# A change to a kernel

A Trainium2 kernel in Tile for eight cores. Each change is traced through the code before it is run; then its result is given, and at the end why.

## The inputs

From the reference program:

~~~python
kernel_name = 'mk_seq_preln_d1_jaxref_r4_c894bc'
~~~

The reference program's inputs, by name, type and shape, before any split over the cores:

~~~text
L0_attn_x: bfloat16 [4, 2048, 256]
L0_attn_wq: bfloat16 [256, 256]
L0_attn_bq: bfloat16 [256]
L0_attn_wk: bfloat16 [256, 256]
L0_attn_bk: bfloat16 [256]
L0_attn_wv: bfloat16 [256, 256]
L0_attn_bv: bfloat16 [256]
L0_attn_wo: bfloat16 [256, 256]
L0_attn_bo: bfloat16 [256]
L0_ffn_Wg: bfloat16 [8, 256, 256]
L0_ffn_Wu: bfloat16 [8, 256, 256]
L0_ffn_Wd: bfloat16 [8, 256, 256]
L0_ffn_Wr: bfloat16 [256, 8]
L0_ffn_temperature: bfloat16 [1]
~~~

## The kernel

This version passes the check below.

~~~python
from concourse import bass, mybir
F32 = mybir.dt.float32
BF16 = mybir.dt.bfloat16
I32 = mybir.dt.int32
ALU = mybir.AluOpType
ACTF = mybir.ActivationFunctionType
ENG = mybir.EngineType
GOLDEN_CENTER = 0.36787944117144233
GOLDEN_LOWER = 0.5 - 0.28768207245178085
GOLDEN_UPPER = 0.5
def input_shard_spec():
    return {"L0_attn_x": (("core_a", "core_b"), None, None)}
MANUAL = {ENG.PE, ENG.DVE, ENG.Activation, ENG.Pool}
class Kern:
    CHUNKS = ((0, 256), (256, 256), (512, 256), (768, 128), (896, 128))
    SAFE = (1e-30, 1e25)
    WARM = 10
    KEEP = 1100
    SPILL = 5
    ROOM = 2
    LAG = 2
    def __init__(self, tc, ins, outs):
        self.tc, self.nc = tc, tc.nc
        self.ins, self.out = ins, outs[0]
        self.qa, self.qb, self.due = [], [], []
        self.cols, self.room = 0, 0
        self.post_exp, self.shifted = [], False
        self.late, self.tiny, self.qd, self.scalers, self.downs = [], [], [], [], 0
    def setup(self):
        nc, tc, ins = self.nc, self.tc, self.ins
        cp = self.const
        x = ins["L0_attn_x"]
        g = nc.gpsimd
        self.pid = nc.partition_id()
        self.par = self.pid % 2
        def load(name, shape, src, eng=None):
            t = cp.tile(shape, BF16, name=name)
            (eng or nc.sync).dma_start(out=t[:], in_=src)
            return t
        w2 = lambda n: ins["L0_attn_" + n][:, :].rearrange("(k p) n -> p k n", p=128)
        row = lambda n: ins["L0_attn_" + n][:].rearrange("(o n) -> o n", o=1)
        xin = lambda c: x[0, 512 * c:512 * (c + 1), :].rearrange("(j p) d -> p j d", p=128)
        xs0 = cp.tile([128, 4, 256], BF16, name="x0")
        for h, e in ((0, nc.sync), (1, nc.scalar)):
            e.dma_start(out=xs0[:, 2 * h:2 * h + 2, :], in_=xin(0)[:, 2 * h:2 * h + 2, :])
        self.x_sb = [xs0]
        self.wraw, self.brow = {}, {}
        self.wraw["wk"] = load("wk", [128, 2, 256], w2("wk"), nc.scalar)
        self.wraw["wq"] = load("wq", [128, 2, 256], w2("wq"), nc.sync)
        self.brow["bk"] = load("bk", [1, 256], row("bk"))
        self.brow["bq"] = load("bq", [1, 256], row("bq"))
        self.wraw["wv"] = load("wv", [128, 2, 256], w2("wv"), nc.sync)
        self.brow["bv"] = load("bv", [1, 256], row("bv"))
        for c in (1, 2, 3):
            self.x_sb.append(load(f"x{c}", [128, 4, 256], xin(c)))
        self.bob = load("bob", [128, 256], ins["L0_attn_bo"][:].partition_broadcast(128))
        self.tb = load("tb", [128, 1], ins["L0_ffn_temperature"][:].partition_broadcast(128))
        self.xo = cp.tile([128, 8, 256], BF16, name="xo")
        for i in range(8):
            nc.sync.dma_start(out=self.xo[:, i, :], in_=x[0, bass.ds(self.par + 256 * i, 128, step=2), :])
        self.wo = load("wo", [128, 2, 256], w2("wo"))
        self.wr = load("wr", [128, 2, 8], ins["L0_ffn_Wr"][:, :].rearrange("(k p) n -> p k n", p=128))
        self.wg = cp.tile([128, 8, 2, 256], BF16, name="wg")
        self.wu = cp.tile([128, 8, 2, 256], BF16, name="wu")
        self.wd = cp.tile([128, 8, 2, 256], BF16, name="wd")
        for e2 in range(4):
            for t, n in ((self.wg, "Wg"), (self.wu, "Wu"), (self.wd, "Wd")):
                nc.sync.dma_start(out=t[:, 2 * e2:2 * e2 + 2, :, :],
                                  in_=ins["L0_ffn_" + n][2 * e2:2 * e2 + 2, :, :].rearrange("e (k p) n -> p e k n", p=128))
        self.ident = cp.tile([128, 128], BF16, name="ident")
        g.memset(self.ident[:], 1.0)
        g.affine_select(out=self.ident[:], in_=self.ident[:], compare_op=ALU.is_equal, fill=0.0,
                        base=0, pattern=[[-1, 128]], channel_multiplier=1)
        self.good = cp.tile([128, 16], F32, name="good")
        nc.vector.memset(self.good[:], 1.0)
        self.ones = cp.tile([128, 1], BF16, name="ones")
        nc.vector.memset(self.ones[:], 1.0)
        self.mhalf = cp.tile([128, 4], F32, name="mhalf")
        g.memset(self.mhalf[:], -0.5)
        self.onerow = cp.tile([1, 128], BF16, name="onerow")
        nc.vector.memset(self.onerow[:], 1.0)
        one = cp.tile([1, 1], BF16, name="one")
        nc.vector.memset(one[:], 1.0)
        z = self.zero = cp.tile([128, 512], BF16, name="zero")
        nc.vector.memset(z[:].bitcast(I32), 0)
        w = self.psd.tile([128, 2, 256], F32, name="pd")
        for _ in range(self.WARM):
            self.mm(w[:].rearrange("p a b -> p (a b)"), self.ident[:], z[:], True, True)
        act = cp.tile([1, 1], F32, name="act")
        nc.scalar.activation(out=act[:], in_=one[:], func=ACTF.Exp)
        pt = self.ps.tile([128, 512], F32, name="pbias", tag="gu")
        for m, n in enumerate(("bk", "bq")):
            for q in range(2):
                nc.tensor.matmul(pt[:, 2 * m + q:2 * m + q + 1], self.brow[n][:, 128 * q:128 * (q + 1)], one[:], start=True, stop=True)
        bs = cp.tile([128, 4], F32, name="bs")
        nc.scalar.copy(bs[:], pt[:, 0:4])
        self.bias = {"bk": bs[:, 0:2], "bq": bs[:, 2:4]}
        ip = cp.tile([128, 1], I32, name="ip")
        g.iota(ip[:], pattern=[[0, 1]], base=0, channel_multiplier=1)
        nc.vector.tensor_scalar(out=ip[:], in0=ip[:], scalar1=16, scalar2=None, op0=ALU.bitwise_and)
        self.half = cp.tile([128, 2], F32, name="half")
        nc.vector.tensor_copy(self.half[:, 0:1], ip[:])
        nc.vector.tensor_scalar(out=self.half[:, 1:2], in0=self.half[:, 0:1], scalar1=8.0, scalar2=None, op0=ALU.is_ge)
        nc.vector.tensor_scalar(out=self.half[:, 0:1], in0=self.half[:, 0:1], scalar1=8.0, scalar2=None, op0=ALU.is_lt)
    def init_v(self, c):
        self.nc.gpsimd.memset(self.V[c][:].bitcast(I32)[:, :, :, 8:16], 0x3F803F80)
    def setup_mask(self):
        nc, cp = self.nc, self.const
        g = nc.gpsimd
        it = cp.tile([128, 64], I32, name="it")
        g.iota(it[:], pattern=[[2, 64]], base=0, channel_multiplier=-1)
        two = cp.tile([128, 2], F32, name="two")
        g.memset(two[:, 0:1], 0.0)
        g.memset(two[:, 1:2], 1.0)
        parf = cp.tile([128, 1], F32, name="parf")
        g.tensor_copy(parf[:], two[:, bass.ds(nc.gpsimd.partition_id() % 2, 1)])
        itf = cp.tile([128, 64], F32, name="itf")
        g.tensor_copy(itf[:], it[:])
        self.mask = cp.tile([128, 1, 1, 64], BF16, name="mask")
        g.tensor_scalar(out=self.mask[:, 0, 0, :], in0=itf[:], scalar1=parf[:, 0:1], scalar2=0.0, op0=ALU.add, op1=ALU.is_ge)
    def check(self, rc):
        v, good = self.nc.vector, self.good
        self.tiny.append(lambda: v.scalar_tensor_tensor(out=good[:], in0=rc, scalar=self.SAFE[0], in1=good[:], op0=ALU.is_ge, op1=ALU.mult))
        self.tiny.append(lambda: v.scalar_tensor_tensor(out=good[:], in0=rc, scalar=self.SAFE[1], in1=good[:], op0=ALU.is_le, op1=ALU.mult))
    def fold_bias(self):
        nc, cp = self.nc, self.const
        pb = self.ps.tile([128, 2, 128], F32, name="pb", tag="gu")
        for k in range(2):
            self.mm(pb[:, k, :], self.brow["bv"][:, 128 * k:128 * (k + 1)], self.onerow[:], True, True)
        bv = cp.tile([128, 2, 128], BF16, name="bvc")
        nc.vector.tensor_copy(bv[:], pb[:])
        po = self.ps.tile([128, 256], F32, name="po", tag="gu")
        for k in range(2):
            self.mm(po[:], bv[:, k, :], self.wo[:, k, :], k == 0, k == 1)
        self.bob2 = cp.tile([128, 256], F32, name="bob2")
        nc.vector.tensor_tensor(out=self.bob2[:], in0=po[:], in1=self.bob[:], op=ALU.add)
    def bias_xo(self, i):
        self.nc.gpsimd.tensor_add(self.xo[:, i, :], self.xo[:, i, :], self.bob2[:])
    def setup3(self):
        nc, cp = self.nc, self.const
        tf = cp.tile([128, 1], F32, name="tf")
        tb = self.tb
        nc.vector.tensor_copy(tf[:], tb[:])
        self.tinv = cp.tile([128, 1], F32, name="tinv")
        nc.vector.reciprocal(self.tinv[:], tf[:])
        nc.vector.tensor_scalar(out=self.tinv[:], in0=self.tinv[:], scalar1=0.5, scalar2=None, op0=ALU.mult)
    def ln_stats(self, src, n, name):
        nc, wp = self.nc, self.small
        st = wp.tile([128, n, 6], F32, name=name + "st")
        mv = wp.tile([128, n, 2], F32, name=name + "mv")
        for j in range(n):
            nc.vector.bn_stats(out=st[:, j, :], in_=src(j))
        for j in range(n):
            nc.vector.bn_aggr(out=mv[:, j, :], in_=st[:, j, :])
        v = wp.tile([128, n], F32, name=name + "v")
        nc.gpsimd.tensor_scalar(out=v[:], in0=mv[:, :, 1], scalar1=1.0, scalar2=1e-5, op0=ALU.mult, op1=ALU.add)
        r = wp.tile([128, n], F32, name=name + "r")
        nc.gpsimd.tensor_tensor(out=r[:], in0=v[:], in1=self.mhalf[:, 0:n], op=ALU.pow)
        return mv, r
    def mm(self, out, lhsT, rhs, start, stop, **kw):
        m = lhsT.shape[-1]
        w = m if self.tail else 32
        for r in range(0, m, w):
            self.nc.tensor.matmul(out[r:r + w], lhsT[:, r:r + w], rhs, start=start, stop=stop, **kw)
        self.cols += rhs.free_size()
    def tr(self, out, in_):
        m = in_.shape[-1]
        w = m if self.tail else 32
        for r in range(0, m, w):
            self.nc.tensor.transpose(out[r:r + w], in_[:, r:r + w], self.ident[:])
        self.cols += 128
    def ln_apply(self, src, dst, mv, r, n):
        for j in range(n):
            self.nc.vector.tensor_scalar(out=dst[:, j, :], in0=src(j), scalar1=mv[:, j, 0:1], scalar2=r[:, j:j + 1],
                                         op0=ALU.subtract, op1=ALU.mult)
    def proj0(self):
        nc = self.nc
        x = self.x_sb[0]
        xn = self.work.tile([128, 4, 256], BF16, name="xn")
        st = [self.ln_stats(lambda j: x[:, 2 * h + j, :], 2, "l1") for h in range(2)]
        pts = [self.ps.tile([128, 2, 256], BF16, name="ptr", tag="gu") for h in range(2)]
        for h in range(2):
            mv, r = st[h]
            self.ln_apply(lambda j: x[:, 2 * h + j, :], xn[:, 2 * h:2 * h + 2], mv, r, 2)
            for t in range(2):
                for k in range(2):
                    self.tr(pts[h][:, k, 128 * t:128 * (t + 1)], xn[:, 2 * h + t, 128 * k:128 * (k + 1)])
        self.xn_tiles(0)
        nc.scalar.copy(self.xnT[0][:, :, 0:256], pts[0][:])
        nc.vector.tensor_copy(self.xnT[0][:, :, 256:512], pts[1][:])
        nc.vector.tensor_copy(self.xnTo[0][:], self.xnT[0][:, :, bass.ds(self.par, 256, step=2)])
        self.k_piece(0, 0)()
        self.q_piece(0, 0)()
    @staticmethod
    def head(g, r):
        return 8 * (g // 2) + 2 * r + g % 2
    def k_piece(self, c, m):
        nc = self.nc
        def f():
            pk = self.ps.tile([128, 512], F32, name="pk", tag="gu")
            for k in range(2):
                self.mm(pk, self.wraw["wk"][:, k, 128 * m:128 * (m + 1)], self.xnT[c][:, k, :], k == 0, k == 1)
            if c < 2:
                nc.scalar.activation(out=self.KT[m][c][:], in_=pk[:], func=ACTF.Identity, bias=self.bias["bk"][:, m:m + 1], scale=1.0)
            else:
                nc.vector.tensor_scalar(out=self.KT[m][c][:], in0=pk[:], scalar1=self.bias["bk"][:, m:m + 1], scalar2=None, op0=ALU.add)
        return f
    def q_piece(self, c, m):
        nc = self.nc
        def f():
            pq = self.ps.tile([128, 256], F32, name="pq", tag="gu")
            for k in range(2):
                self.mm(pq, self.wraw["wq"][:, k, 128 * m:128 * (m + 1)], self.xnTo[c][:, k, :], k == 0, k == 1)
            for e in range(2):
                nc.vector.tensor_scalar(out=self.QT[2 * m + e][c][:], in0=pq[:], scalar1=self.bias["bq"][:, m:m + 1],
                                        scalar2=self.half[:, e:e + 1], op0=ALU.add, op1=ALU.mult)
        return f
    def xn_tiles(self, c):
        self.xnT[c] = self.xtp.tile([128, 2, 512], BF16, name="xnT")
        self.xnTo[c] = self.xtp.tile([128, 2, 256], BF16, name="xnTo")
    def v_pieces(self, c):
        nc = self.nc
        def p_v(h):
            def f():
                pv = self.ps.tile([128, 2, 256], F32, name="pv", tag="gu")
                for jj in range(2):
                    j = 2 * h + jj
                    for k in range(2):
                        self.mm(pv[:, jj, :], self.xnT[c][:, k, 128 * j:128 * (j + 1)], self.wraw["wv"][:, k, :], k == 0, k == 1)
                (nc.scalar.copy if c < 2 else nc.vector.tensor_copy)(self.V[c][:, 2 * h:2 * h + 2, :, 0:16], pv[:].rearrange("p j (h i) -> p j h i", i=16))
            return f
        return [p_v(0), p_v(1)]
    def ln_pieces(self, c):
        x = self.x_sb[c]
        st = {}
        def p_st():
            st["mv"], st["r"] = self.ln_stats(lambda j: x[:, j, :], 4, "l1")
        def p_ln():
            self.xn[c] = self.work.tile([128, 4, 256], BF16, name="xn")
            self.ln_apply(lambda j: x[:, j, :], self.xn[c], st["mv"], st["r"], 4)
        return p_st, p_ln
    def tr_piece(self, c):
        nc = self.nc
        def f():
            xn = self.xn[c]
            self.xn_tiles(c)
            pt = self.ps.tile([128, 2, 512], BF16, name="ptr", tag="gu")
            for j in range(4):
                for k in range(2):
                    self.tr(pt[:, k, 128 * j:128 * (j + 1)], xn[:, j, 128 * k:128 * (k + 1)])
            nc.vector.tensor_copy(self.xnT[c][:], pt[:])
            nc.vector.tensor_copy(self.xnTo[c][:], self.xnT[c][:, :, bass.ds(self.par, 256, step=2)])
        return f
    def pairs(self, c):
        q0, n = self.CHUNKS[c]
        d = q0 // 64
        full = lambda js, col: [(j, 0, n, col + n * i) for i, j in enumerate(js)]
        if n == 256:
            res = [([(d + 3, 192, 64, 0), (d, 0, 256, 64)], 320, ((0, 2),)),
                   ([(d + 1, 64, 64, 0), (d + 2, 128, 128, 64), (d + 1, 128, 128, 192)], 320, ((0, 2),))]
            res[0] = (res[0][0][::-1],) + res[0][1:]
            rest = [(j, j + 1) for j in range(0, d, 2)]
        else:
            x = 2 if d % 4 == 2 else 1
            js = list(range(d))
            tail, js = js[d - x:], js[:d - x]
            res = [([(d, 0, 128, 64), (d + 1, 64, 64, 0)] + full(tail, 192), 192 + n * x, ((0, 2),))]
            rest, m = [], -(-len(js) // 4)
            for i in range(m):
                k = -(-len(js) // (m - i))
                rest.append(js[:k])
                js = js[k:]
        rest = [(full(js, 0), n * len(js), ()) for js in rest]
        return rest + res if c < len(self.CHUNKS) - 1 else res + rest
    def later(self, n, f, g=0):
        self.due.append([n, f, g])
    def run_due(self):
        now, wait = [], []
        for d in self.due:
            d[0] -= 1
            if d[0] <= 0 and (d[2] <= self.room or self.tail):
                self.room -= d[2]
                now.append(d[1])
            else:
                wait.append(d)
        self.due = wait
        for f in now:
            f()
    def attn(self):
        nc = self.nc
        self.tail = False
        seq = []
        for c, (q0, nq) in enumerate(self.CHUNKS):
            for g in range(4):
                ps = self.pairs(c)
                done = 0
                tot = sum(len(p[0]) for p in ps)
                for n, (blks, w, masks) in enumerate(ps):
                    seq.append(dict(c=c, g=g, blks=blks, w=w, masks=masks, first=done, tot=tot, last=(n == len(ps) - 1), start=(n == 0), P={}))
                    done += len(blks)
        N = len(seq)
        left = {c: sum(1 for s in seq if s["c"] == c) for c in range(len(self.CHUNKS))}
        O = None
        self.Osb = {}
        credit = 0.0
        c0 = -1
        self.qk(seq[0], 0)()
        for n in range(N + self.LAG):
            if n < N:
                self.qk(seq[n], 1)()
                if n == 0 and not self.shifted:
                    for f in self.v_pieces(0):
                        f()
            self.pop_tiny(2)
            ex = self.qk(seq[n + 1], 0) if n + 1 < N else None
            self.cols, self.room = 0, self.ROOM
            if n < N:
                c = seq[n]["c"]
                rem = left[c]
                if c != c0:
                    c0 = c
                    self.start_chunk(c, n)
                todo = len(self.qa) + self.downs
                credit = min(3.0, credit + todo / (rem + (self.SPILL if n + rem < N else 0))) if todo else 0.0
                held = sum(d[2] for d in self.due if d[0] <= 1) + sum(g for m, f, g in self.qb if m <= n)
                if self.qa and credit >= 1 and self.qa[0][0] and held < self.room:
                    self.qa.pop(0)[1]()
                    credit -= 1
                    self.room -= 1
            if ex:
                ex()
            while self.post_exp:
                self.post_exp.pop(0)()
            if n >= self.LAG:
                a = seq[n - self.LAG]
                if a["start"]:
                    O = self.pso.tile([128, 512], F32, name="O")
                self.av(a, O)
                if a["last"]:
                    nq = self.CHUNKS[a["c"]][1]
                    ob = self.osb.tile([128, 256], BF16, name="Osb")
                    nc.vector.tensor_copy(ob[:, 0:nq], O[:, 0:nq])
                    self.Osb[a["g"]] = ob
                    if a["g"] == 3:
                        self.post(a["c"], dict(self.Osb))
            self.pop_tiny(2)
            if n < N:
                self.run_due()
                while self.qb and self.qb[0][0] <= n:
                    m, f, g = self.qb.pop(0)
                    self.room -= g
                    f()
                    self.pop_tiny(1)
                while credit >= 1:
                    if self.qa and not self.qa[0][0] and self.room > 0:
                        self.qa.pop(0)[1]()
                        self.room -= 1
                    elif self.qd:
                        self.qd.pop(0)()
                        self.downs -= 1
                    else:
                        break
                    credit -= 1
                self.run_scale()
                left[c] -= 1
                if self.LAG <= n < N - 2 and not a["last"]:
                    while self.cols < self.KEEP * seq[n]["w"] / 512:
                        self.mm(O[:, 256:512], self.ident[:], self.zero[:, 0:256], False, False, skip_group_check=True)
            self.flush_late()
        self.tail, self.fin, self.fill = True, None, 768
        while not self.fin or self.downs:
            self.cols = 0
            self.run_due()
            if self.qa:
                self.qa.pop(0)[1]()
            if self.qd:
                self.qd.pop(0)()
                self.downs -= 1
            self.run_scale()
            self.flush_late()
            if not self.fin:
                self.pop_tiny(99)
                while self.cols < self.fill:
                    self.mm(O[:, 256:512], self.ident[:], self.zero[:, 0:256], False, False, skip_group_check=True)
        self.fin()
        while self.due:
            self.run_due()
    def run_scale(self):
        if self.scalers and self.scalers[0]():
            self.scalers.pop(0)
    def pop_tiny(self, k):
        for _ in range(k):
            if self.tiny:
                self.tiny.pop(0)()
    def flush_late(self):
        while self.late:
            self.late.pop(0)()
            self.pop_tiny(1)
    def start_chunk(self, c, n):
        if self.shifted or c > 3:
            return
        K, Q = self.k_piece, self.q_piece
        when = ((None, None, None, 0, 1, 0, 2, 3, 5), (0, 1, 2, 4, 5, 6, 8, 11, 13), (0, 1, 2, 5, 7, 8, 10, 16, 19), (0, 0, 1, 4, 5))[c]
        todo = [K(c, 0)] + self.v_pieces(c) + [K(c, 1), Q(c, 1)]
        if c < 3:
            todo += list(self.ln_pieces(c + 1)) + [self.tr_piece(c + 1), Q(c + 1, 0)]
        self.qb += sorted([(n + w, f, int(i not in (5, 6))) for i, (w, f) in enumerate(zip(when, todo)) if w is not None], key=lambda t: t[0])
        if c == 0:
            self.qb.append((n + 6, self.fold_bias, 2))
    def qk(self, s, u):
        nc = self.nc
        g, w = s["g"], s["w"]
        q0, nq = self.CHUNKS[s["c"]]
        qt, qs = q0 // 256, q0 % 256
        S = self.pss.tile([128, 2, 512], F32, name="S")
        P = self.pp.tile([128, 2, 512], BF16, name="P")
        for (j, qo, k, col) in s["blks"]:
            for b in range(2):
                r = 2 * u + b
                nc.tensor.matmul(S[:, b, col:col + k], self.KT[g // 2][j // 4][32 * r:32 * r + 32, 128 * (j % 4):128 * (j % 4 + 1)],
                                 self.QT[g][qt][32 * r:32 * r + 32, qs + qo:qs + qo + k], start=True, stop=not self.shifted)
                if self.shifted:
                    nc.tensor.matmul(S[:, b, col:col + k], self.ko[32 * r:32 * r + 32, :],
                                     self.QM[g][qt][32 * r:32 * r + 32, qs + qo:qs + qo + k], start=False, stop=True)
        s["P"][u] = P
        def ex():
            nc.scalar.activation(out=P[:, :, 0:w], in_=S[:, :, 0:w], func=ACTF.Exp, scale=0.25)
            for col, m in s["masks"]:
                v = P[:, :, col:col + 64 * m].rearrange("p b (m t) -> p b m t", t=64)
                (nc.vector if s["c"] == 0 and u else nc.gpsimd).tensor_mul(v, v, self.mask[:].to_broadcast([128, 2, m, 64]))
        return ex
    def av(self, s, O):
        nc = self.nc
        g = s["g"]
        nq = self.CHUNKS[s["c"]][1]
        for i, (j, qo, k, col) in enumerate(s["blks"]):
            for r in range(4):
                nc.tensor.matmul(O[32 * r:32 * r + 32, qo:qo + k], self.V[j // 4][:, j % 4, self.head(g, r), :], s["P"][r // 2][:, r % 2, col:col + k],
                                 start=(s["first"] + i == 0), stop=(s["first"] + i == s["tot"] - 1))
    def post(self, c, Osb):
        nc = self.nc
        q0, nq = self.CHUNKS[c]
        T = nq // 128
        st = {}
        def p1():
            if not self.shifted:
                for t in range(T):
                    self.bias_xo(q0 // 128 + t)
            pt = self.ps.tile([128, 2, 16, 32], BF16, name="pot", tag="gu")
            for t in range(T):
                for g in range(4):
                    self.tr(pt[:, t, 8 * (g // 2):8 * (g // 2) + 8, :].rearrange("p (r e) i -> p r e i", e=2)[:, :, g % 2, :], Osb[g][:, 128 * t:128 * (t + 1)])
            rc = self.small.tile([128, 2, 16, 1], F32, name="rc")
            nc.vector.reciprocal(rc[:, 0:T], pt[:, 0:T, :, 16:17])
            if not self.shifted:
                for t in range(T):
                    self.check(rc[:, t, :, 0])
            on = self.work.tile([128, 2, 16, 16], BF16, name="on")
            for t in range(T):
                nc.vector.tensor_tensor(out=on[:, t], in0=pt[:, t, :, 0:16], in1=rc[:, t].to_broadcast([128, 16, 16]), op=ALU.mult)
            st["on"] = on
            self.later(1, p2, 1)
        def p2():
            pt = self.ps.tile([128, 2, 256], BF16, name="pat", tag="gu")
            on = st["on"][:].rearrange("p t h i -> p t (h i)")
            for k in range(2):
                for t in range(T):
                    self.tr(pt[:, k, 128 * t:128 * (t + 1)], on[:, t, 128 * k:128 * (k + 1)])
            at = self.work.tile([128, 2, 256], BF16, name="at")
            nc.vector.tensor_copy(at[:, :, 0:nq], pt[:, :, 0:nq])
            st["at"] = at
            self.later(1, p3, 1)
        def p3():
            px = self.ps.tile([128, 2, 256], F32, name="px", tag="gu")
            at = st["at"]
            for t in range(T):
                for k in range(2):
                    self.mm(px[:, t, :], at[:, k, 128 * t:128 * (t + 1)], self.wo[:, k, :], k == 0, k == 1)
            x1 = self.x1p.tile([128, 2, 256], F32, name="x1")
            i0 = q0 // 128
            nc.vector.tensor_tensor(out=x1[:, 0:T], in0=px[:, 0:T], in1=self.xo[:, i0:i0 + T, :], op=ALU.add)
            st["x1"] = x1
            st["mv"], st["r"] = self.ln_stats(lambda t: x1[:, t, :], T, "l2")
            if self.tail:
                self.fill = 1536
                warm = self.small.tile([1, 1], BF16, name="warm")
                nc.scalar.activation(out=warm[:], in_=self.ones[0:1, :], func=ACTF.Silu)
            self.later(1, p3b)
        def p3b():
            x1 = st["x1"]
            xn = self.work.tile([128, 2, 256], BF16, name="xn2")
            self.ln_apply(lambda t: x1[:, t, :], xn, st["mv"], st["r"], T)
            st["xn"] = xn
            self.later(1, p4, 1)
        def p4():
            pt = self.ps.tile([128, 2, 256], BF16, name="pxt", tag="gu")
            for k in range(2):
                for t in range(T):
                    self.tr(pt[:, k, 128 * t:128 * (t + 1)], st["xn"][:, t, 128 * k:128 * (k + 1)])
            xt = self.x1p.tile([128, 2, 256], BF16, name="xt2")
            nc.vector.tensor_copy(xt[:, :, 0:nq], pt[:, :, 0:nq])
            st["xt"] = xt
            if c == len(self.CHUNKS) - 1 and not self.shifted:
                self.send_flags()
            self.later(1, p5, 1)
        def p5():
            pl = self.ps.tile([128, 2, 8], F32, name="pl", tag="gu")
            for t in range(T):
                for k in range(2):
                    self.mm(pl[:, t, :], st["xt"][:, k, 128 * t:128 * (t + 1)], self.wr[:, k, :], k == 0, k == 1)
            if c == len(self.CHUNKS) - 1:
                self.route(pl, T, st, None)
                self.fin = lambda: self.last_ffn(c, st)
            else:
                self.route(pl, T, st, lambda: self.later(1, p6, 1))
                self.ffn_pieces(c, st)
        def p6():
            pw = self.ps.tile([16, 128], BF16, name="pw", tag="gu")
            nc.tensor.transpose(pw[0:8 * T], st["W"][:, :, 0:T].rearrange("p e t -> p (e t)"), self.ident[:])
            wt = self.work.tile([16, 128], BF16, name="wt")
            nc.vector.tensor_copy(wt[0:8 * T], pw[0:8 * T])
            dr = self.dram.tile([16, 128], BF16, name=f"wdr{c}")
            nc.sync.dma_start(out=dr[0:8 * T], in_=wt[0:8 * T])
            wb = self.wbp.tile([128, 8, 256], BF16, name="wb")
            nc.sync.dma_start(out=wb[:, :, 0:nq], in_=dr[0:8 * T].rearrange("a q -> (a q)").partition_broadcast(128).rearrange("p (e q) -> p e q", e=8))
            st["wb"] = wb
            self.later(3, lambda: st.update(ready=True))
        self.later(1, p1, 1)
    def route(self, pl, N, st, done):
        nc, sp = self.nc, self.small
        v = nc.vector
        T = lambda n, k=8: sp.tile([128, N, k], F32, name=f"{n}{N}")
        th, z, d, ds, w, fb, m8, rp, fw, u = (T(n) for n in ("th", "zone", "d", "dist", "rw", "fb", "m8", "rep", "fw", "u"))
        ws, no, rs = (T(n, 1) for n in ("ws", "no", "rs"))
        last = done is None
        W = st["W"] = sp.tile([128, 8, N], F32 if last else BF16, name=f"W{N}{last}")
        nc.scalar.activation(out=th[:], in_=pl[:, 0:N, :], func=ACTF.Tanh, scale=self.tinv[:, 0:1])
        q = self.tiny.append
        def exps_by_tanh():
            t2, a, b = (sp.tile([128, 2, N, 8], F32, name=n) for n in ("tt", "ta", "tb"))
            nc.scalar.activation(out=t2[:, 0], in_=ds[:], func=ACTF.Tanh, scale=-5.0)
            nc.scalar.activation(out=t2[:, 1], in_=ds[:], func=ACTF.Tanh, scale=-0.5 / 0.3)
            q(lambda: v.tensor_scalar(out=a[:], in0=t2[:], scalar1=-1.0, scalar2=1.0, op0=ALU.mult, op1=ALU.add))
            q(lambda: v.reciprocal(a[:], a[:]))
            q(lambda: v.scalar_tensor_tensor(out=b[:], in0=t2[:], scalar=1.0, in1=a[:], op0=ALU.add, op1=ALU.mult))
            return b[:, 0], b[:, 1]
        def exps():
            nc.scalar.activation(out=w[:], in_=ds[:], func=ACTF.Exp, scale=-10.0)
            nc.scalar.activation(out=fb[:], in_=ds[:], func=ACTF.Exp, scale=-1.0 / 0.3)
        def start():
            q(lambda: v.tensor_scalar(out=d[:], in0=th[:], scalar1=0.5, scalar2=0.5 - GOLDEN_CENTER, op0=ALU.mult, op1=ALU.add))
            q(lambda: v.scalar_tensor_tensor(out=ds[:], in0=d[:], scalar=-1.0, in1=d[:], op0=ALU.mult, op1=ALU.max))
            q(lambda: v.tensor_scalar(out=z[:], in0=th[:], scalar1=2 * GOLDEN_LOWER - 1, scalar2=None, op0=ALU.is_ge))
            q(lambda: v.scalar_tensor_tensor(out=z[:], in0=th[:], scalar=2 * GOLDEN_UPPER - 1, in1=z[:], op0=ALU.is_le, op1=ALU.mult))
            if self.tail:
                def go():
                    rest(*exps_by_tanh())
                q(go)
            else:
                q(lambda: self.later(1, lambda: (exps(), self.later(1, rest))))
        def rest(w0=w[:], fb=fb):
            q(lambda: v.tensor_mul(w[:], w0, z[:]))
            for t in range(N):
                q(lambda t=t: v.max(out=m8[:, t, :], in_=fb[:, t, :]))
            q(lambda: v.tensor_reduce(out=ws[:], in_=w[:], axis=mybir.AxisListType.X, op=ALU.add))
            q(lambda: v.memset(m8[:, :, 2:8], 2.0))
            q(lambda: v.tensor_scalar(out=no[:], in0=ws[:], scalar1=1e-8, scalar2=None, op0=ALU.is_lt))
            for t in range(N):
                q(lambda t=t: v.match_replace(out=rp[:, t, :], in_to_replace=m8[:, t, :], in_values=fb[:, t, :], imm_value=0.0))
            q(lambda: v.tensor_sub(fw[:], fb[:], rp[:]))
            for t in range(N):
                q(lambda t=t: v.scalar_tensor_tensor(out=u[:, t, :], in0=fw[:, t, :], scalar=no[:, t, :], in1=w[:, t, :], op0=ALU.mult, op1=ALU.add))
            q(lambda: v.tensor_reduce(out=rs[:], in_=u[:], axis=mybir.AxisListType.X, op=ALU.add))
            q(lambda: v.tensor_scalar(out=rs[:], in0=rs[:], scalar1=1e-8, scalar2=None, op0=ALU.max))
            q(lambda: v.reciprocal(rs[:], rs[:]))
            for t in range(N):
                q(lambda t=t: v.tensor_scalar(out=W[:, :, t], in0=u[:, t, :], scalar1=rs[:, t, :], scalar2=1.0 if last else 0.5, op0=ALU.mult, op1=ALU.mult))
            if done:
                q(done)
        if self.tail:
            start()
        else:
            self.later(1, start)
    def ffn_pieces(self, c, st):
        nc = self.nc
        q0, nq = self.CHUNKS[c]
        T = nq // 128
        ne = 256 // nq
        U = 8 // ne
        H, A, HW = {}, {}, {}
        D = {}
        def mm(ps, w, u):
            for e in range(ne):
                for i in range(2):
                    for k in range(2):
                        self.mm(ps[:, e, i, :], w[:, ne * u + e, k, 128 * i:128 * (i + 1)], st["xt"][:, k, 0:nq], k == 0, k == 1)
        shape = [128, ne, 2, nq]
        def ps(name):
            if self.tail:
                t = self.pss.tile([128, 2, 512], F32, name="S")
                return t[:, 0, :].rearrange("p (e i q) -> p e i q", e=ne, i=2)
            return self.ps.tile(shape, F32, name=name, tag="gu")[:]
        def gate(u):
            def f():
                pg = ps("pg")
                mm(pg, self.wg, u)
                t = self.work.tile(shape, BF16, name="tanh", tag="tanh")
                tanh = lambda: nc.scalar.activation(out=t[:], in_=pg, func=ACTF.Tanh, scale=0.5)
                if self.tail:
                    tanh()
                else:
                    self.post_exp.append(tanh)
                def fin():
                    a = self.work.tile(shape, BF16, name="sil", tag="sil")
                    nc.vector.scalar_tensor_tensor(out=a[:], in0=t[:], scalar=1.0, in1=pg, op0=ALU.add, op1=ALU.mult)
                    A[u] = a
                self.late.append(fin)
            return f
        def up(u):
            def f():
                pu = ps("pu")
                mm(pu, self.wu, u)
                def fin():
                    h = self.hp.tile(shape, BF16, name="h", tag="h")
                    nc.vector.tensor_tensor(out=h[:], in0=pu, in1=A.pop(u)[:], op=ALU.mult)
                    H[u] = h
                self.late.append(fin)
            return f
        def scale(u):
            hw = self.hp.tile(shape, BF16, name="hw", tag="hw")
            w = st["wb"][:, ne * u:ne * (u + 1), 0:nq].rearrange("p e (o q) -> p e o q", o=1).to_broadcast(shape)
            (nc.vector if self.tail else nc.gpsimd).tensor_tensor(out=hw[:], in0=H[u][:], in1=w, op=ALU.mult)
            HW[u] = hw
        def down(u):
            def f():
                if u == 0:
                    D["d"] = self.psd.tile([128, 2, 256], F32, name="pd")
                d = D["d"]
                n = 0
                for e in range(ne):
                    for t in range(T):
                        for i in range(2):
                            self.mm(d[:, t, :], HW[u][:, e, i, 128 * t:128 * (t + 1)], self.wd[:, ne * u + e, i, :],
                                    u == 0 and n == 0, u == U - 1 and e == ne - 1 and i == 1, skip_group_check=True)
                            n += 1
                if u == U - 1:
                    def fin():
                        y = self.work.tile([128, 256 * T], BF16, name=f"y{T}")
                        nc.vector.tensor_tensor(out=y[:].rearrange("p (t d) -> p t d", t=T), in0=d[:, 0:T], in1=st["x1"][:, 0:T], op=ALU.add)
                        self.later(1, lambda: self.send(c, y))
                    if self.tail:
                        self.later(1, fin)
                    else:
                        fin()
            return f
        def next_scale():
            u = D.setdefault("u", 0)
            if u < U and st.get("ready") and u in H:
                scale(u)
                D["u"] += 1
                self.qd.append(down(u))
            return D["u"] == U
        for u in range(U):
            self.qa.append((True, gate(u)))
            self.qa.append((False, up(u)))
        self.scalers.append(next_scale)
        self.downs += U
    def last_ffn(self, c, st):
        nc = self.nc
        q0, nq = self.CHUNKS[c]
        assert nq == 128
        shape = [128, 2, 2, 128]
        d = [self.pss.tile([128, 2, 512], F32, name="S") for _ in range(2)]
        H, late = {}, {}
        def gu(u):
            p = []
            for w in (self.wg, self.wu):
                t = [self.ps, self.ps, self.psd, self.pso][2 * (u % 2) + len(p)].tile(shape, F32, name="pg", tag=("gu", "gu", "pd", "O")[2 * (u % 2) + len(p)])
                for e in range(2):
                    for i in range(2):
                        for k in range(2):
                            self.mm(t[:, e, i, :], w[:, 2 * u + e, k, 128 * i:128 * (i + 1)], st["xt"][:, k, 0:128], k == 0, k == 1)
                p.append(t)
            a = self.work.tile(shape, BF16, name="sil", tag="sil")
            nc.scalar.activation(out=a[:], in_=p[0][:], func=ACTF.Silu)
            h = H[u] = self.hp.tile(shape, BF16, name="h", tag="h")
            nc.vector.tensor_tensor(out=h[:], in0=p[1][:], in1=a[:], op=ALU.mult)
            self.pop_tiny(8)
        def slot(e):
            if e < 4:
                return d[e // 2][:, 0, 256 * (e % 2):256 * (e % 2) + 256]
            if e not in late:
                pool, tag = ((self.psd, "pd"), (self.ps, "gu"), (self.ps, "gu"), (self.pso, "O"))[e - 4]
                late[e] = pool.tile([128, 2, 256], F32, name="dl", tag=tag)
            return late[e][:, 0, :]
        def dn(u):
            for e in range(2):
                o = slot(2 * u + e)
                for i in range(2):
                    self.mm(o, H[u][:, e, i, :], self.wd[:, 2 * u + e, i, :], i == 0, i == 1)
        self.pop_tiny(7)
        for u in range(4):
            if u == 2 and not self.shifted:
                count = self.count_flags(d[1][0:1, 1, 0:1])
            gu(u)
            if u == 3 and not self.shifted:
                count()
            if u >= 2:
                dn(u - 2)
        self.pop_tiny(99)
        y = self.work.tile([128, 256], BF16, name="y1")
        acc = d[0][:, 1, 0:256]
        wf = st["W"]
        x1 = st["x1"][:, 0, :]
        Z = {}
        def z(*es):
            for e in es:
                Z[e] = self.hp.tile([128, 256], BF16, name="z", tag="hw")
                nc.scalar.activation(out=Z[e][:], in_=slot(e), func=ACTF.Copy, scale=wf[:, e, 0:1])
        def add(*es):
            for e in es:
                self.mm(acc, self.ident[:], Z[e][:], e == 0, e == 6)
        z(0, 1, 2, 3)
        dn(2)
        dn(3)
        z(4, 6)
        add(0, 1, 2, 3, 4, 6)
        for e in (5, 7):
            v = self.x1p.tile([128, 256], F32, name="xa")
            nc.vector.scalar_tensor_tensor(out=v[:], in0=slot(e), scalar=wf[:, e, 0:1], in1=x1, op0=ALU.mult, op1=ALU.add)
            x1 = v[:]
        nc.vector.tensor_tensor(out=y[:], in0=acc, in1=x1, op=ALU.add)
        if not self.shifted:
            self.bad = nc.values_load(self.badt[0:1, 0:1], min_val=0, max_val=1)
        self.send(c, y)
    def send_flags(self):
        nc, tc = self.nc, self.tc
        gm = self.small.tile([128, 1], F32, name="gm")
        nc.vector.tensor_reduce(out=gm[:], in_=self.good[:], axis=mybir.AxisListType.X, op=ALU.min)
        y = self.small.tile([128, 2], BF16, name="fl")
        nc.vector.tensor_copy(y[:], gm[:].to_broadcast([128, 2]))
        rv = self.flags = self.const.tile([128, 8, 2], BF16, name="rvf")
        with tc.collective(replica_groups=[list(range(8))], shared_outs=[rv[:]], sems=1) as cc:
            (sem,) = cc.sems
            inc = cc.remote_dma_broadcast_einops(rv[:], y[:], remote_sem=sem, repeat="R p f -> S p R f")
            cc.wait_inc(sem, inc, acquire=[rv[:]])
    def send(self, c, y):
        nc, tc = self.nc, self.tc
        q0, nq = self.CHUNKS[c]
        T = nq // 128
        w = 256 * T
        rv = self.rvp.tile([128, 8, w], BF16, name=f"rv{w}")
        with tc.collective(replica_groups=[list(range(8))], shared_outs=[rv[:]], sems=1) as cc:
            (sem,) = cc.sems
            inc = cc.remote_dma_broadcast_einops(rv[:], y[:], remote_sem=sem, repeat="R p f -> S p R f")
            cc.wait_inc(sem, inc, acquire=[rv[:]])
        o = self.out[:, 2 * q0:2 * (q0 + nq), :].rearrange("b (t p two) d -> b p t two d", two=2, p=128)
        r = rv[:].rearrange("p (b two) (t d) -> b p t two d", two=2, d=256)
        if c == len(self.CHUNKS) - 1:
            o = self.out[:, 2 * q0:2 * (q0 + nq), :].rearrange("b (p two) d -> p b (two d)", two=2)
            r = rv[:].rearrange("p (b two) d -> p b (two d)", two=2)
            for b, eng in ((0, nc.sync), (2, nc.scalar)):
                eng.dma_start(out=o[:, b:b + 2], in_=r[:, b:b + 2])
            return
        for b in range(4):
            for t in range(T):
                nc.sync.dma_start(out=o[b, :, t], in_=r[b, :, t])
    def count_flags(self, p):
        nc = self.nc
        f = self.small.tile([128, 1], BF16, name="ff")
        nc.vector.tensor_reduce(out=f[:], in_=self.flags[:], axis=mybir.AxisListType.XY, op=ALU.min)
        self.badt = self.const.tile([1, 1], I32, name="bad")
        def count():
            nc.tensor.matmul(p, f[:], self.ones[:], start=True, stop=True)
            self.tiny.append(lambda: nc.vector.tensor_scalar(out=self.badt[:], in0=p, scalar1=127.5, scalar2=None, op0=ALU.is_lt))
        return count
    def rerun(self):
        nc = self.nc
        v = nc.vector
        self.shifted = True
        self.ko = self.fb.tile([128, 128], BF16, name="ko")
        v.memset(self.ko[:], 0.0)
        for r in range(4):
            v.memset(self.ko[32 * r:32 * r + 1, :], 1.0)
        self.QM = [[self.fb.tile([128, 256], BF16, name=f"QM{g}_{c}") for c in range(4)] for g in range(4)]
        for g in range(4):
            for c in range(4):
                v.memset(self.QM[g][c][:], 0.0)
        par = self.fb.tile([128, 1], F32, name="parv")
        two = self.fb.tile([128, 2], F32, name="twov")
        v.memset(two[:, 0:1], 0.0)
        v.memset(two[:, 1:2], 1.0)
        v.tensor_copy(par[:], two[:, bass.ds(nc.vector.partition_id() % 2, 1)])
        neg = self.fb.tile([128, 2, 512], BF16, name="neg")
        for i in range(2):
            it = self.fb.tile([128, 512], I32, name="itv")
            nc.gpsimd.iota(it[:], pattern=[[1, 512]], base=-256 * i, channel_multiplier=-2)
            fl = self.fb.tile([128, 512], F32, name="flv")
            v.tensor_copy(fl[:], it[:])
            v.tensor_scalar(out=fl[:], in0=fl[:], scalar1=par[:, 0:1], scalar2=0.5, op0=ALU.subtract, op1=ALU.is_ge)
            v.tensor_scalar(out=neg[:, i, :], in0=fl[:], scalar1=-1e30, scalar2=None, op0=ALU.mult)
        for i in range(8):
            mx = self.work.tile([128, 16, 4], F32, name="mx")
            for h in range(16):
                g, r = h // 4, h % 4
                for c in range(i // 2 + 1):
                    S = self.pss.tile([128, 2, 512], F32, name="S")
                    nc.tensor.matmul(S[:, 0, :], self.QT[g][i // 2][32 * r:32 * r + 32, 128 * (i % 2):128 * (i % 2) + 128],
                                     self.KT[g // 2][c][32 * r:32 * r + 32, :], start=True, stop=True)
                    src = S[:, 0, :]
                    if c == i // 2:
                        t = self.fb.tile([128, 512], F32, name="flv")
                        v.tensor_tensor(out=t[:], in0=src, in1=neg[:, i % 2, :], op=ALU.add)
                        src = t[:]
                    v.tensor_reduce(out=mx[:, h, c:c + 1], in_=src, axis=mybir.AxisListType.X, op=ALU.max)
            m = self.work.tile([128, 16], F32, name="m")
            v.tensor_reduce(out=m[:], in_=mx[:, :, 0:i // 2 + 1], axis=mybir.AxisListType.X, op=ALU.max)
            nm = self.work.tile([128, 16], BF16, name="nm")
            v.tensor_scalar(out=nm[:], in0=m[:], scalar1=-1.0, scalar2=None, op0=ALU.mult)
            pt = self.ps.tile([128, 1024], BF16, name="pnm", tag="gu")
            nc.tensor.transpose(pt[0:16, 0:128], nm[:], self.ident[:])
            nt = self.nmt[i] = self.const.tile([16, 128], BF16, name=f"nmT{i}")
            v.tensor_copy(nt[:], pt[0:16, 0:128])
        for h in range(16):
            g, r = h // 4, h % 4
            for i in range(8):
                nc.sync.dma_start(out=self.QM[g][i // 2][32 * r:32 * r + 1, 128 * (i % 2):128 * (i % 2) + 128], in_=self.nmt[i][h:h + 1, :])
        self.attn()
    def run(self):
        tc = self.tc
        with (
            tc.sbuf_pool(name="const", bufs=1) as self.const,
            tc.sbuf_pool(name="work", bufs=2) as self.work,
            tc.sbuf_pool(name="small", bufs=2) as self.small,
            tc.sbuf_pool(name="x1p", bufs=3) as self.x1p,
            tc.sbuf_pool(name="wbp", bufs=2) as self.wbp,
            tc.sbuf_pool(name="rvp", bufs=2) as self.rvp,
            tc.sbuf_pool(name="xtp", bufs=2) as self.xtp,
            tc.sbuf_pool(name="fb", bufs=1) as self.fb,
            tc.sbuf_pool(name="hp", bufs=9) as self.hp,
            tc.sbuf_pool(name="osb", bufs=8) as self.osb,
            tc.sbuf_pool(name="pp", bufs=8) as self.pp,
            tc.tile_pool(name="dram", bufs=1, space=bass.MemoryType.DRAM) as self.dram,
            tc.psum_pool(name="ps", bufs=2) as self.ps,
            tc.psum_pool(name="psd", bufs=1) as self.psd,
            tc.psum_pool(name="pso", bufs=1) as self.pso,
            tc.psum_pool(name="pss", bufs=2) as self.pss,
        ):
            with tc.manual_schedule(engines=MANUAL):
                cp = self.const
                self.xnTo, self.xnT = {}, {}
                self.KT = [[cp.tile([128, 512], BF16, name=f"KT{g}_{c}") for c in range(4)] for g in range(2)]
                self.QT = [[cp.tile([128, 256], BF16, name=f"QT{g}_{c}") for c in range(4)] for g in range(4)]
                self.V = [cp.tile([128, 4, 16, 32], BF16, name=f"V{c}") for c in range(4)]
                self.tail = True
                self.setup()
                self.proj0()
                self.xn = {}
                self.init_v(0)
                self.setup_mask()
                for c in (1, 2, 3):
                    self.init_v(c)
                self.setup3()
                self.attn()
                with tc.If(self.bad > 0):
                    self.nmt = {}
                    self.rerun()
def kernel(tc, ins, outs):
    Kern(tc, ins, outs).run()
~~~

## The check

Each version is built for the chip and then run in the instruction-level simulator with its race detector on. The run must end, and the outputs must be finite and agree with the reference within bounds. A version can fail by a data race, a semaphore race, a deadlock, NaN or inf, wrong values, a read of memory that it has not written, or a refusal by the build. The simulator fills memory that was never written with NaN and refuses most reads of bytes that still belong to an earlier tile. Tile gives a tile its slot at its first write; tiles of one tag take their slots in the order in which the code first writes them, while other ready work may be reordered; a deadlock over slots is found when the kernel is built.

## Change 1, to the kernel above

~~~diff
--- before.py
+++ after.py
@@ -320,13 +320,13 @@
                 if c != c0:
                     c0 = c
                     self.start_chunk(c, n)
-                todo = len(self.qa) + self.downs
+                todo = len(self.qa) + 0.5 * self.downs
                 credit = min(3.0, credit + todo / (rem + (self.SPILL if n + rem < N else 0))) if todo else 0.0
                 held = sum(d[2] for d in self.due if d[0] <= 1) + sum(g for m, f, g in self.qb if m <= n)
-                if self.qa and credit >= 1 and self.qa[0][0] and held < self.room:
-                    self.qa.pop(0)[1]()
+                if self.qa and credit >= 1 and held <= self.room - 2:
+                    self.qa.pop(0)()
                     credit -= 1
-                    self.room -= 1
+                    self.room -= 2
             if ex:
                 ex()
             while self.post_exp:
@@ -351,16 +351,10 @@
                     self.room -= g
                     f()
                     self.pop_tiny(1)
-                while credit >= 1:
-                    if self.qa and not self.qa[0][0] and self.room > 0:
-                        self.qa.pop(0)[1]()
-                        self.room -= 1
-                    elif self.qd:
-                        self.qd.pop(0)()
-                        self.downs -= 1
-                    else:
-                        break
-                    credit -= 1
+                while self.qd and credit >= 0.5 and self.cols < 1100:
+                    self.qd.pop(0)()
+                    self.downs -= 1
+                    credit -= 0.5
                 self.run_scale()
                 left[c] -= 1
                 if self.LAG <= n < N - 2 and not a["last"]:
@@ -368,11 +362,11 @@
                         self.mm(O[:, 256:512], self.ident[:], self.zero[:, 0:256], False, False, skip_group_check=True)
             self.flush_late()
         self.tail, self.fin, self.fill = True, None, 768
-        while not self.fin or self.downs:
+        while not self.fin or self.downs or self.due:
             self.cols = 0
             self.run_due()
             if self.qa:
-                self.qa.pop(0)[1]()
+                self.qa.pop(0)()
             if self.qd:
                 self.qd.pop(0)()
                 self.downs -= 1
@@ -383,8 +377,6 @@
                 while self.cols < self.fill:
                     self.mm(O[:, 256:512], self.ident[:], self.zero[:, 0:256], False, False, skip_group_check=True)
         self.fin()
-        while self.due:
-            self.run_due()
     def run_scale(self):
         if self.scalers and self.scalers[0]():
             self.scalers.pop(0)
@@ -485,13 +477,13 @@
                 self.fill = 1536
                 warm = self.small.tile([1, 1], BF16, name="warm")
                 nc.scalar.activation(out=warm[:], in_=self.ones[0:1, :], func=ACTF.Silu)
-            self.later(1, p3b)
+            self.later(1 + (c < len(self.CHUNKS) - 1), p3b)
         def p3b():
             x1 = st["x1"]
             xn = self.work.tile([128, 2, 256], BF16, name="xn2")
             self.ln_apply(lambda t: x1[:, t, :], xn, st["mv"], st["r"], T)
             st["xn"] = xn
-            self.later(1, p4, 1)
+            self.later(1 + (c < len(self.CHUNKS) - 1), p4, 1)
         def p4():
             pt = self.ps.tile([128, 2, 256], BF16, name="pxt", tag="gu")
             for k in range(2):
@@ -587,7 +579,7 @@
         T = nq // 128
         ne = 256 // nq
         U = 8 // ne
-        H, A, HW = {}, {}, {}
+        H, HW = {}, {}
         D = {}
         def mm(ps, w, u):
             for e in range(ne):
@@ -600,32 +592,26 @@
                 t = self.pss.tile([128, 2, 512], F32, name="S")
                 return t[:, 0, :].rearrange("p (e i q) -> p e i q", e=ne, i=2)
             return self.ps.tile(shape, F32, name=name, tag="gu")[:]
-        def gate(u):
-            def f():
-                pg = ps("pg")
-                mm(pg, self.wg, u)
-                t = self.work.tile(shape, BF16, name="tanh", tag="tanh")
-                tanh = lambda: nc.scalar.activation(out=t[:], in_=pg, func=ACTF.Tanh, scale=0.5)
-                if self.tail:
-                    tanh()
-                else:
-                    self.post_exp.append(tanh)
-                def fin():
-                    a = self.work.tile(shape, BF16, name="sil", tag="sil")
-                    nc.vector.scalar_tensor_tensor(out=a[:], in0=t[:], scalar=1.0, in1=pg, op0=ALU.add, op1=ALU.mult)
-                    A[u] = a
-                self.late.append(fin)
-            return f
-        def up(u):
-            def f():
-                pu = ps("pu")
-                mm(pu, self.wu, u)
-                def fin():
-                    h = self.hp.tile(shape, BF16, name="h", tag="h")
-                    nc.vector.tensor_tensor(out=h[:], in0=pu, in1=A.pop(u)[:], op=ALU.mult)
-                    H[u] = h
-                self.late.append(fin)
-            return f
+        def unit(u):
+            pu = ps("pu")
+            mm(pu, self.wu, u)
+            up = self.work.tile(shape, BF16, name="up", tag="up")
+            nc.vector.tensor_copy(up[:], pu)
+            pg = ps("pg")
+            mm(pg, self.wg, u)
+            t = self.work.tile(shape, BF16, name="tanh", tag="tanh")
+            tanh = lambda: nc.scalar.activation(out=t[:], in_=pg, func=ACTF.Tanh, scale=0.5)
+            if self.tail:
+                tanh()
+            else:
+                self.post_exp.append(tanh)
+            a = self.work.tile(shape, BF16, name="gu", tag="sil")
+            nc.vector.tensor_tensor(out=a[:], in0=pg, in1=up[:], op=ALU.mult)
+            def fin():
+                h = self.hp.tile(shape, BF16, name="h", tag="h")
+                nc.vector.scalar_tensor_tensor(out=h[:], in0=t[:], scalar=1.0, in1=a[:], op0=ALU.add, op1=ALU.mult)
+                H[u] = h
+            self.late.append(fin)
         def scale(u):
             hw = self.hp.tile(shape, BF16, name="hw", tag="hw")
             w = st["wb"][:, ne * u:ne * (u + 1), 0:nq].rearrange("p e (o q) -> p e o q", o=1).to_broadcast(shape)
@@ -661,8 +647,7 @@
                 self.qd.append(down(u))
             return D["u"] == U
         for u in range(U):
-            self.qa.append((True, gate(u)))
-            self.qa.append((False, up(u)))
+            self.qa.append(lambda u=u: unit(u))
         self.scalers.append(next_scale)
         self.downs += U
     def last_ffn(self, c, st):
~~~

### Trace

1. The hunks, in order.
 - Loop head: `todo` weights downs by 0.5; one `unit` call replaces gate; it takes 2 of `room`.
 - Loop end: ups leave; downs cost 0.5 credit and need `self.cols < 1100`.
 - Tail: the loop also drains `due`; the drain after `fin()` goes.
 - `p3b` and `p4` scheduling: one iteration more for chunks 0-3.
 - `ffn_pieces`: `gate`/`up` merge into `unit`; new SBUF tag "up" (pool `work`, 2 slots); "sil" now holds gate*up; `A` goes. Two "gu" PSUM tiles per unit, or two "S" tiles in the tail.
 - `qa` holds plain callables.

2. Names. Are all uses of `qa` converted? The loop head and the tail use `self.qa.pop(0)()`, the up loop is removed, and the append is `lambda u=u: unit(u)`. `A.pop(u)` is gone together with `A`. `last_ffn` has its own `H`. Inside `unit`, `up`, `pg`, `t` are locals of one call, so the stored `tanh` and `fin` bind to their own unit.

3. Arithmetic. Old h: ((t+1)*pg)*pu. New: (t+1)*(pg*up). The router's factor 0.5 in `W` (when not `last`) still makes silu. The bf16 rounding of `up` and `a` is of the size of the old rounding of `a`.

4. Operands. `tensor_copy(up[:], pu)` has one PSUM input on VectorE; `a` has one PSUM input, `pg`, and one SBUF input; `fin` reads SBUF only. The outputs are bf16 in SBUF. The Trainium skill's PSUM page allows at most one PSUM tensor input per VectorE instruction; this keeps to it. Shapes: [128,1,2,256] or [128,2,2,128], 2 KiB of F32, one bank.

5. SBUF space: `up` adds 2 x 1024 B. Per-partition sum, small tiles rounded to 32 B:
 - const: x 8192, wk/wq/wv 3072, bias rows 1536, bob 512, xo 4096, wo 1024, expert weights 24576, zero 1024, KT 8192, QT 8192, V 16384, nmT 2048, bob2 1024, bvc 512; the rest 1696. Total 82080.
 - work: xn 2048, on/at/xn2 3072, wt 256, tanh/sil/up 3072, y2 1024, y1 512, mx/m/nm 352 = 10336, x2 = 20672.
 - small: about 2048 x2 = 4096. x1p: 4096 x3 = 12288. wbp 8192. rvp: 12288 x2 = 24576. xtp 6144.
 - fb: 256+8192+64+2048x3 = 14656. hp: 2048 x9 = 18432. osb 4096. pp 16384.
 Sum 211616 B. The limit is about 208 KiB. It fits, with about 1,200 B left, so this is tight and depends on padding. PSUM tags do not change: gu 2, pd 1, O 1, S 4 banks.

6. Is there an unordered pair on `pg`? In the main loop `a` (VectorE) is emitted in `unit`, `tanh` (ScalarE) after `ex`. No data joins them, and the PSUM page says two reads by different engines of one bank x quadrant collide. Tile, however, serializes any same-bank pair of two engines within a tensor, so the later-emitted `tanh` is made to wait for `a`. In the tail the order is `tanh`, then `a`. No cycle: `a` waits only for PE's matmul and the copy ahead of it; `tanh` waits for `a`; nothing before `a` on VectorE waits for that `tanh`.

7. Order of `t`. First write: `tanh`, drained by `while self.post_exp` after `ex()`. Read: `fin`, run by `flush_late` at the end of the same iteration. At most one unit per iteration, so two slots suffice. `unit` needs `n < N` and the drain of `post_exp` is unconditional, so nothing is left over into the tail.

8. gu slots. `pu` frees at the VectorE copy, `pg` at `a` and `tanh`; all are emitted in that iteration before any other gu tile except those of `run_due` and `qb`, whose writes come later on PE. With `held <= self.room - 2` and ROOM 2, a unit starts only when nothing is due. Even where `qb` drives `room` negative, each tile's readers are emitted before the next iteration's writes, so slots wait but do not lock.

9. Could nine "h" or "hw" slots fill and lock DVE or Pool? Items per chunk: 8, 16, 24, 16, 16; N = 80. Chunk 0: post at n=9, p1 9, p2 10, p3 11, p3b 13, p4 15, p5 16; route ends near 25, `ready` near 28. Units from 17 on: at most 8 live "h". Chunk 1: post 25, p5 about 32, when the scales of chunk 0 (28 to 35) have freed five. Chunk 2: post 49, p5 56, ready about 68. Chunk 3: post 65, p5 72-73; about three h of chunk 2 plus four: 7. The bound of 9 holds.
 For "hw": downs are taken from 0.5 credit, before credit can reach 1 for a unit, so queued downs go first except in iterations with a unit (2048 columns). A full chunk leaves 8, and the next chunk's scales start several iterations later. Nine slots hold.

10. x1p (3) and wbp (2). x1 of chunk 3 (near 67) needs y of chunk 0, emitted before about 45. wb of chunk 3 needs the scales of chunk 1, near 44-52. Both earlier.

11. Does the new tail loop end? Chunk 4's post comes at n=81: p1 at tail trip 1, p2 2, p3 3, p3b 4, p4 5, p5 6, which sets `fin`. Once `fin` is set the loop no longer calls `pop_tiny(99)`. Would chunk 3's route then be stuck? Its start comes near n=74, its `rest` near 77, thirteen tinies at four per iteration end near 81, so p6 runs at trip 1 and `ready` at trip 4. Even a start in trip 2 puts `done` there, ready at 6. So `downs` reaches 0, and each `due` entry counts down. Chunk 4's own tinies stay for `last_ffn`, which pops them.

12. Draining `due` before `fin()` puts chunk 3's `send` ahead of the last chunk on every core alike. `last_ffn` and `send(c, y)` add nothing to `due`, so the dropped drain loses no work. Its two "S" tiles follow tail units whose readers were all emitted before the exit.

13. The rerun uses the same functions with empty queues; `qa` and `downs` are zero at its start.

14. Weighing. No fault found. The riskiest new access is the pair of readers of `pg`, closed by Tile's same-bank serialization; next is the space, closed at 211616 of about 212,800 B. The forecast is a pass, with the small space margin as the main doubt.

Verdict before the run: it passes the check (chance of passing: 81 in 100).

### Result

The version passed the check.

## Why change 1 passed

A near version deadlocked:

~~~text
concourse.bass_interp.DeadlockException: Deadlock detected!
Tile pg_5967 (needed by I-5968, InstMatmult from kernel.py::164) is waiting for a slot of tag 'pd' of pool 'psd' (bufs=1); all of that tag's slots are held by pd_5866.
If the tiles on a line above must be live at the same time, raise bufs= for their tag or give some of them another tag.
Core 0, ins I-5969, InstMatmult from kernel.py::164 deadlocked waiting for instruction I-5968, InstMatmult from kernel.py::164 to start in instruction I-5969
Core 0, ins I-5970, InstMatmult from kernel.py::164 deadlocked waiting for instruction I-5969, InstMatmult from kernel.py::164 to start in instruction I-5970
[cut]
~~~

From that version to this one:

~~~diff
--- before.py
+++ after.py
@@ -363,5 +363,5 @@
             self.flush_late()
         self.tail, self.fin, self.fill = True, None, 768
-        while not self.fin or self.downs:
+        while not self.fin or self.downs or self.due:
             self.cols = 0
             self.run_due()
@@ -378,6 +378,4 @@
                     self.mm(O[:, 256:512], self.ident[:], self.zero[:, 0:256], False, False, skip_group_check=True)
         self.fin()
-        while self.due:
-            self.run_due()
     def run_scale(self):
         if self.scalers and self.scalers[0]():
~~~

The weakest place is the handover of the one-slot `psd` pool from chunk 3 to `last_ffn`. In the tail the last `down` does not emit the add that reads `d`; it queues it with `self.later(1, fin)`. On the trace's own timing `ready` comes in trip 4, the four downs run in trips 5 to 8 and `self.fin` is set in trip 6. After trip 8 `downs` is 0 while the add is still in `due`.

The near version's `while not self.fin or self.downs` would stop there, and `self.fin()` runs `last_ffn`, whose `gu(1)` takes a "pg" tile of tag "pd". The message shows pg_5967 waiting for that slot, held by pd_5866; the tiles of a tag are first written in code order, and chunk 3's `d` is the last one named "pd" before `last_ffn`. Its reader came only in the later drain, behind `last_ffn`'s own work in the order of the manually scheduled engines. With `or self.due`, one more trip emits the add and the next one `send`, so the slot is released first.

The rule comes from the message (bufs=1, slot held) and the code's emission order. The unchanged kernel has the near version's loop lines; there the earlier `p3b` and `p4`, and the extra `pop_tiny(1)` for the second late closure of each gate and up pair, likely let the add come out before the loop ended (not run as a count).

On a chip. No chip run of this version is shown, and a pass in the simulator leaves that open.

The trace in hindsight. The right outcome was reached without the deciding point. Steps 11 and 12 ran the new loop, but saw in `or self.due` only an earlier `send`; the queued read of `pd` was missed, although step 11's trips give it.

Step 8, "a unit starts only when nothing is due", is false: `held` sums `d[2]`, so zero-weight entries such as `p3b` may be due.

Step 9, "before credit can reach 1 for a unit", is false: with its `p5` at 16, iteration 17 adds 12/(7+5) = 1.0 in one go.

Step 5's 211616 bytes recount correctly, and the build settles the space doubt. The pass also settles, for the simulator only, the two readers of `pg`.

To carry over. When a change delays work in a software queue, list the queued closures still pending at the loop's exit and check that each reader of a one-slot PSUM tile is emitted before the next tile of that tag.
